# A change to a kernel

A Trainium2 kernel in raw Bass. Each change is traced through the code before it is run; then its result is given, and at the end why.

## The inputs

From the reference program:

~~~python
kernel_name = 'mk_cond_seq_d2_seqx_r4_29a394'
~~~

The reference program's inputs, by name, type and shape:

~~~text
x: float32 [16, 256, 256]
cond_2048: float32 [16, 512]
mask_BxSx1_fk1: float32 [16, 256, 1]
mask_BxS_ik0: int32 [16, 256]
L0_cond_ln_w: float32 [256]
L0_cond_ln_b: float32 [256]
L0_cond_Wq: float32 [256, 256]
L0_cond_bq: float32 [256]
L0_cond_Wk: float32 [256, 256]
L0_cond_bk: float32 [256]
L0_cond_Wv: float32 [256, 256]
L0_cond_bv: float32 [256]
L0_cond_W_emb: float32 [512, 512]
L0_cond_b_emb: float32 [512]
L0_cond_ln2_w: float32 [256]
L0_cond_ln2_b: float32 [256]
L0_cond_W_out: float32 [256, 256]
L0_cond_b_out: float32 [256]
L1_cond_norm_scale: float32 [256]
L1_cond_norm_bias: float32 [256]
L1_cond_Wq: float32 [256, 256]
L1_cond_bq: float32 [256]
L1_cond_Wk: float32 [256, 256]
L1_cond_bk: float32 [256]
L1_cond_Wv: float32 [256, 256]
L1_cond_bv: float32 [256]
L1_cond_film_emb_W: float32 [512, 512]
L1_cond_film_emb_b: float32 [512]
L1_cond_film_norm_scale: float32 [256]
L1_cond_film_norm_bias: float32 [256]
L1_cond_film_out_W: float32 [256, 256]
L1_cond_film_out_b: float32 [256]
~~~

## The kernel

This version passes the check below. Parts that the changes do not touch are left out, as marked.

~~~python
from contextlib import ExitStack
import concourse.bass as bass
from concourse import mybir
P = 128
ACT = mybir.ActivationFunctionType
ALU = mybir.AluOpType
F32 = mybir.dt.float32
F16 = mybir.dt.float16
I32 = mybir.dt.int32
AX_X = mybir.AxisListType.X
EPS = 1e-5
Z_SCALE = 256.0
W_SCALE = 64.0
G_SCALE = 64.0
QKV_SCALE = Z_SCALE * W_SCALE
G = 32
OUT_SCALE = G_SCALE * W_SCALE * 2.0
MASK0 = 1.0e6
MASK1 = 1.0e30
BIG = 3.0e38
COLUMNS = 14
class Item:
    def __init__(self, index, sequences, layers):
        self.index = index
        self.parity = index % 2
        self.exists = 0 <= index < sequences * layers
        self.layer = index // sequences
        self.sequence = index - self.layer * sequences
        self.first_two = index < 2
        self.starts_layer = index % sequences == 0
def two_layers(nc, x, cond_t, mask0_row, mask1_row, mask0_col, mask1_col, identity, indicators,
               columns, rows, w_in, w_emb, w_out, out):
    B, S, D = x.shape
    L = w_in.shape[0]
    TE = w_emb.shape[1]
    T, C, EC = S // P, D // P, TE // P
    DH = (32, 16)
    HEADS = [D // d for d in DH]
    HC = [P // d for d in DH]
    N = T * D
    W = 3 * D
    LAST = B * L
    SCALE_ON_DVE, SHIFT_ON_DVE = LAST - 2, LAST - 2
# ... lines 44 to 50 stand in the diff
    x_dram = x.rearrange("b (t p) f -> p b t f", p=P)
    out_dram = out.rearrange("b (t p) f -> p b t f", p=P)
    mask_dram = nc.dram_tensor("mask_rows", (L, B, S), F32, kind="Internal").ap()
    film_dram = nc.dram_tensor("film_rows", (L, 4 * B, P), F32, kind="Internal").ap()
    ctx = ExitStack()
    with ctx:
        def sb(name, shape, dt=F32):
            return ctx.enter_context(nc.sbuf_tensor(name, shape, dt))
        def pair(name, shape, dt=F32):
            return [sb(f"{name}{i}", shape, dt) for i in range(2)]
        def bank(name, banks=1):
            return ctx.enter_context(nc.psum_tensor(name, [P, banks * BANK], F32))
        def sem(name):
            return ctx.enter_context(nc.semaphore(name))
        x_all = sb("x_all", [P, B * N])
        ident = sb("ident", [P, P])
        head_ind = sb("head_ind", [P, sum(HC)])
        block_mask = [None, sb("block_mask1", [P, P])]
        col = sb("col", [P, L * COLUMNS])
        w_raw = [sb(f"w_raw{l}", [P, C * W]) for l in range(L)]
        wo_raw = [sb(f"wo_raw{l}", [P, C * D]) for l in range(L)]
        bo = 2 * D
        wemb = [sb(f"wemb{l}", [P, EC * 2 * D]) for l in range(L)]
        row_b = [sb(f"row_b{l}", [P, 3 * D]) for l in range(L)]
        w_hi = [sb(f"w_hi{l}", [P, C * W], F16) for l in range(L)]
        w_lo = [sb(f"w_lo{l}", [P, C * W], F16) for l in range(L)]
        lnw = [sb(f"lnw{l}", [P, C]) for l in range(L)]
        wo_hi = [sb(f"wo_hi{l}", [P, C * D], F16) for l in range(L)]
        wo_lo = [sb(f"wo_lo{l}", [P, C * D], F16) for l in range(L)]
        fold = [sb(f"fold{l}", [P, C * P]) for l in range(L)]
        kb = [sb(f"kb{l}", [P, C * P]) for l in range(L)]
        qv_row = sb("qv_row", [P, 2 * D])
        bias_row, bias_ones = sb("bias_row", [1, 2 * D]), sb("bias_ones", [1, P])
        cond = sb("cond", [P, EC * B])
        cond_s = sb("cond_s", [P, EC * G])
        film_parts, part_sum = sb("film_parts", [P, 2 * D]), sb("part_sum", [P, B])
        cond_tanh_half = sb("cond_tanh_half", [P, EC * B])
        film = [sb(f"film{l}", [P, 4 * B]) for l in range(L)]
        film_col = [sb(f"film_col{l}", [P, 4 * B]) for l in range(L)]
        film_row = [sb(f"film_row{l}", [4 * B, P]) for l in range(L)]
        v_mask = [sb(f"v_mask{l}", [P, B * T]) for l in range(L)]
        m0c = sb("m0c", [P, B * T])
        m1c = sb("m1c", [P, B * T], I32)
        m0r = sb("m0r", [B, S])
# ... lines 95 to 153 left out
        g_turned, gt_made = map(sem, ("g_turned", "gt_made"))
# ... lines 155 to 165 left out
        y_done, y_rsum_ready, y_n_ready, y_bn, y_stats_ready = map(
            sem, ("y_done", "y_rsum_ready", "y_n_ready", "y_bn", "y_stats_ready"))
        y_ve_ready, y_rstd_ready, y_z_ready, h_half_ready, h_half_late, h_late = map(
            sem, ("y_ve_ready", "y_rstd_ready", "y_z_ready", "h_half_ready", "h_half_late", "h_late"))
        h_ready, th_ready, g_ready, g_hi_ready, g_lo_ready = map(
            sem, ("h_ready", "th_ready", "g_ready", "g_hi_ready", "g_lo_ready"))
        x_plus_ready, o_done, x_new, out_out = map(sem, ("x_plus_ready", "o_done", "x_new", "out_out"))
        block = ctx.enter_context(nc.Block())
        def item(front, back):
            return Item(front - back, B, L)
        def at(j):
            return Item(j, B, L)
        def do(operation, a, *rest):
            if a.exists:
                operation(a, *rest)
# ... lines 181 to 206 left out
        def out_bank(a):
            late = (ps_eo[:, :], ps_k[:, :], ps_eq[:, :], ps_y[:, 0:BANK], ps_y[:, BANK:2 * BANK])
            return late[(a.index - LAST_OUTS) % len(late)] if a.index >= LAST_OUTS else ps_eo[:, :]
# ... lines 210 to 214 left out
        def _(sp):
# ... lines 216 to 271 left out
            def turn_g_high(a):
                j, p = a.index, a.parity
                sp.wait_ge(g_hi_ready, j + 1)
                if not a.first_two:
                    sp.wait_ge(o_done, j - 1)
                sp.dma_start_transpose(gt_hi[p][:, :].rearrange("p (m r) -> p m r", r=P), g_hi[p][:, :])\
                  .then_inc(gt_hi_in[p], 16)
            def turn_g_low(a):
                j, p = a.index, a.parity
                sp.wait_ge(g_lo_ready, j + 1)
                if not a.first_two:
                    sp.wait_ge(o_done, j - 1)
                sp.dma_start_transpose(gt_lo[p][:, :].rearrange("p (m r) -> p m r", r=P), g_lo[p][:, :])\
                  .then_inc(gt_lo_in[p], 16)
            def store(a):
                if a.layer == L - 1:
                    sp.wait_ge(x_new, a.index + 1)
                    sp.dma_start(out_dram[:, a.sequence:a.sequence + 1],
                                 sequence_of(a).rearrange("p (a t f) -> p a t f", a=1, t=T)).then_inc(out_out, 16)
            def first_steps():
                load_column_terms()
                load_k_weights()
                load_masks()
                load_qv_weights()
                store_mask_rows()
                load_bias_rows()
                mask_row(at(0))
                mask_row(at(1))
                mask_row(at(2))
                mask_row(at(3))
                store_film_rows(0)
                film_rows_of(at(0))
                turn_z_low(at(4))
                turn_z_high(at(4))
                mask_row(at(4))
                film_rows_of(at(1))
                turn_z_low(at(5))
                turn_z_high(at(5))
                mask_row(at(5))
                film_rows_of(at(2))
                mask_row(at(6))
                turn_z_low(at(6))
                turn_z_high(at(6))
                turn_g_high(at(0))
                turn_g_low(at(0))
                mask_row(at(7))
                film_rows_of(at(3))
                turn_g_high(at(1))
                turn_z_low(at(7))
                turn_z_high(at(7))
                turn_g_low(at(1))
                film_rows_of(at(4))
                turn_z_low(at(8))
                turn_z_high(at(8))
                mask_row(at(8))
                film_rows_of(at(5))
                turn_g_low(at(2))
                turn_g_high(at(2))
                turn_z_low(at(9))
                turn_z_high(at(9))
            def step(s):
                do(film_rows_of, item(s, 10))
                do(mask_row, item(s, 7))
# ... lines 335 to 342 stand in the diff
                store(at(25))
                store(at(26))
                store(at(27))
                store(at(28))
                store(at(29))
                store(at(30))
                store(at(31))
            first_steps()
            for s in range(16, 43):
                step(s)
            last_steps()
            sp.wait_ge(out_out, 16 * B)
        @block.scalar
        def _(act):
            def load(tile, source, sem):
                act.dma_start(tile, source).then_inc(sem, 16)
            def load_chunked(tile, source, chunks, sem):
                load(tile[:, :].rearrange("p (c n) -> p c n", c=chunks), source.rearrange("(c p) n -> p c n", p=P), sem)
            def load_sequences(first, n, sem):
                load(x_all[:, first * N:(first + n) * N].rearrange("p (a t f) -> p a t f", a=n, t=T),
                     x_dram[:, first:first + n], sem)
            def load_group(i):
                load_sequences(*X_GROUPS[i], x_in[i])
            def load_identity():
                load(ident[:, :], identity, ident_in)
            def load_indicators():
                load(head_ind[:, :], indicators, const_in)
            def exp_table():
                act.wait_ge(consts_made, 1)
                nc.scalar.activation(act_first[:, :], neg_half[:, :], ACT.Exp)
            def load_embedding(l, c):
                load(wemb[l][:, c * 2 * D:(c + 1) * 2 * D], w_emb[l, c * P:(c + 1) * P, :], wemb_in[l])
            def load_out_weights(l):
                load_chunked(wo_raw[l], w_out[l], C, wo_in[l])
            def load_in_weights(l):
                load_chunked(w_raw[l], w_in[l], C, wqv_in[l])
            def load_rows(l):
                load(row_b[l][:, :], rows[l].partition_broadcast(P), rows_in[l])
            def load_cond():
                load(cond[:, :], cond_t, cond_in)
                load(m0c[:, :], mask0_col, cond_in)
                load(m1c[:, :], mask1_col, cond_in)
            def cond_half_tanh():
                act.wait_ge(cond_in, 48)
                nc.scalar.activation(cond_tanh_half[:, :], cond[:, :], ACT.Tanh, scale=0.5).then_inc(cond_tanh, 1)
            def k_weights_high(l):
                for c in range(C):
                    act.wait_ge(wk_full, C * l + c + 1)
                    w = slice(c * W, c * W + D)
                    nc.scalar.activation(w_hi[l][:, w], w_raw[l][:, w], ACT.Copy).then_inc(wk_high, 1)
            def qv_weights_high(l):
                for c in range(C):
                    act.wait_ge(wqv_full, C * l + c + 1)
                    w = slice(c * W + D, (c + 1) * W)
                    nc.scalar.activation(w_hi[l][:, w], w_raw[l][:, w], ACT.Copy).then_inc(wqv_high, 1)
            def out_weights_high(l):
                act.wait_ge(wo_in[l], 16)
                nc.scalar.activation(wo_hi[l][:, :], wo_raw[l][:, :], ACT.Copy, scale=W_SCALE).then_inc(wo_hi_made, 1)
            def film_parts_copy(l):
                act.wait_ge(film_parts_done, l + 1)
                if l:
                    act.wait_ge(film_done, l)
                nc.scalar.activation(film_parts[:, :], film_part_rows, ACT.Copy).then_inc(film_parts_in, 1)
            def film_rows(l):
                act.wait_ge(film_turned_done, l + 1)
                nc.scalar.activation(film_row[l][:, :], film_turned, ACT.Copy).then_inc(film_row_ready, 1)
            def x_normalise(a):
                j, p = a.index, a.parity
                act.wait_ge(x_shift_ready, j + 1)
                if not a.first_two:
                    act.wait_ge(*z_read(j - 2))
                for t in range(T):
                    last = nc.scalar.activation(part(z[p], t), part(sequence_of(a), t), ACT.Identity,
                                                scale=x_rstd[p][:, t:t + 1], bias=x_shift[p][:, t:t + 1])
                last.then_inc(z_ready, 1)
            def z_high(a):
                j, p = a.index, a.parity
                act.wait_ge(z_ready, j + 1)
                if j - 2 >= EARLY:
                    act.wait_ge(zt_hi_in[p], z_landed(j - 2))
                    act.wait_ge(*z_read(j - 2))
                nc.scalar.activation(z_hi[p][:, :], z[p][:, :], ACT.Identity, bias=z_plus[:, 0:1]).then_inc(z_hi_ready, 1)
            def turned_z_high(a):
                j, p = a.index, a.parity
                act.wait_ge(z_turned, j + 1)
                if not a.first_two:
                    act.wait_ge(k_done, j - 1)
                    for t in range(T):
# ... lines 431 to 437 stand in the diff
                act.wait_ge(k_neg_ready, j + 1)
                if not a.first_two:
                    act.wait_ge(ekr_done, j - 1)
                    act.wait_ge(k_rsum_ready, j - 1)
                for c in range(C):
                    last = nc.scalar.activation(part(ek[p], c), part(k_neg[p], c), ACT.Exp, scale=-1.0,
                                                bias=k_neg_max[p][:, c:c + 1], accum_out=k_sum[p][:, c:c + 1])
                last.then_inc(ek_ready, 1)
            def scale_exp_k(a):
                if a.layer == 1:
                    j, p = a.index, a.parity
                    act.wait_ge(k_rsum_ready, j + 1)
                    for c in range(C):
                        last = nc.scalar.activation(part(ek[p], c), part(ek[p], c), ACT.Copy, scale=k_rsum[p][:, c:c + 1])
                    last.then_inc(ek_scaled, 1)
            def exp_k_turned(a):
                j, p = a.index, a.parity
                act.wait_ge(ekr_done, j + 1)
                if not a.first_two:
                    act.wait_ge(att_done, j - 1)
                nc.scalar.activation(ek_row[p][:, :], ps_eo[:, :], ACT.Copy).then_inc(ek_row_ready, 1)
            def v_masked(a, t):
                j, p = a.index, a.parity
                act.wait_ge(qv_done[t], j + 1)
                if a.index == 0:
                    act.wait_ge(vmask_made, 1)
                if not a.first_two:
                    act.wait_ge(att_done, j - 1)
                m = t * B + a.sequence
                nc.scalar.activation(part(v[p], t), ps_qv[:, t * BANK + D:(t + 1) * BANK], ACT.Copy,
                                     scale=v_mask[a.layer][:, m:m + 1]).then_inc(v_ready[t], 1)
            def exp_q(a):
                j, p = a.index, a.parity
                act.wait_ge(q_sub_ready, j + 1)
                if not a.first_two:
                    act.wait_ge(eqt_done, j - 1)
                nc.scalar.activation(eq[p][:, :], q_sub[p][:, :], ACT.Exp, scale=1.0 / QKV_SCALE).then_inc(eq_ready, 1)
            def exp_q_turned(a):
                j, p = a.index, a.parity
                act.wait_ge(eqt_done, j + 1)
                if not a.first_two:
                    act.wait_ge(y_done, j - 1)
                nc.scalar.activation(eq_t[p][:, :], ps_eq[:, :], ACT.Copy).then_inc(eq_t_ready, 1)
            def half_tanh(a):
# ... lines 482 to 485 left out
                elif j <= LATE:
# ... lines 487 to 490 left out
            def g_high(a):
                j, p = a.index, a.parity
                act.wait_ge(g_ready, j + 1)
                if not a.first_two:
                    act.wait_ge(gt_hi_in[p], 8 * (j - p))
                    act.wait_ge(g_lo_ready, j - 1)
                nc.scalar.activation(g_hi[p][:, :], ps_g[:, :], ACT.Copy, scale=G_SCALE).then_inc(g_hi_ready, 1)
            def first_steps():
# ... lines 499 to 568 left out
                g_high(at(0))
# ... lines 570 to 578 left out
                g_high(at(1))
# ... lines 580 to 591 left out
                g_high(at(2))
# ... lines 593 to 598 left out
            def step(s):
                do(exp_q, item(s, 6))
                if s == 17:
                    qv_weights_high(1)
                do(half_tanh, item(s, 9))
                do(v_masked, item(s, 5), 1)
                do(scale_exp_k, item(s, 5))
                if s == 15:
                    film_parts_copy(1)
                do(exp_q_turned, item(s, 6))
                if s == 19:
                    film_rows(1)
                do(g_high, item(s, 9))
                do(x_normalise, item(s, 2))
                do(z_high, item(s, 2))
                do(exp_k_turned, item(s, 5))
                do(exp_k, item(s, 4))
                do(v_masked, item(s, 4), 0)
                if s == 16:
                    k_weights_high(1)
                if s == 12:
                    out_weights_high(1)
            def last_steps():
                exp_q(at(28))
                half_tanh(at(25))
                v_masked(at(29), 1)
                g_high(at(25))
                exp_q_turned(at(28))
                scale_exp_k(at(29))
                exp_k_turned(at(29))
                exp_k(at(30))
                half_tanh(at(26))
                v_masked(at(30), 0)
                exp_q(at(29))
                v_masked(at(30), 1)
                scale_exp_k(at(30))
                g_high(at(26))
                exp_q_turned(at(29))
                exp_q(at(30))
                half_tanh(at(27))
                exp_k(at(31))
                exp_q_turned(at(30))
                exp_k_turned(at(30))
                scale_exp_k(at(31))
                v_masked(at(31), 1)
                v_masked(at(31), 0)
                exp_k_turned(at(31))
# ... lines 646 to 657 stand in the diff
            for s in range(12, 34):
                step(s)
            last_steps()
        @block.gpsimd
        def _(pool):
            pool.wait_ge(consts_made, 1)
            def indicators_in_place():
                pool.wait_ge(const_in, 16)
                first = 0
                for l in range(L):
                    for p in range(2):
                        sums = att_e[l][p][:, :].rearrange("p (c h e) -> p c h e", c=C, e=DH[l] + 1)[:, :, :, DH[l]]
                        for c in range(C):
                            last = pool.tensor_copy(sums[:, c, :], head_ind[:, first:first + HC[l]])
                    first += HC[l]
                last.then_inc(ind_made, 1)
            def k_weights_low(l):
                for c in range(C):
                    pool.wait_ge(wk_high, C * l + c + 1)
                    w = slice(c * W, c * W + D)
                    last = pool.tensor_tensor(w_lo[l][:, w], w_raw[l][:, w], w_hi[l][:, w], ALU.subtract)
                last.then_inc(wk_ready[l], 1)
            def qv_weights_low(l):
                for c in range(C):
                    pool.wait_ge(wqv_high, C * l + c + 1)
                    w = slice(c * W + D, (c + 1) * W)
                    last = pool.tensor_tensor(w_lo[l][:, w], w_raw[l][:, w], w_hi[l][:, w], ALU.subtract)
                last.then_inc(wqv_ready[l], 1)
            def x_variance(a):
                if a.index >= X_VAR_ON_DVE:
                    j = a.index
                    pool.wait_ge(x_stats_ready, j + 1)
                    pool.wait_ge(x_rstd_ready, j - 1)
                    x_variance_of(a, pool).then_inc(x_ve_ready, 1)
            def x_power(a):
                j, p = a.index, a.parity
                pool.wait_ge(*varied(j))
                if not a.first_two:
                    pool.wait_ge(z_ready, j - 1)
                pool.tensor_tensor(x_rstd[p][:, :], x_ve[p][:, :], neg_half[:, :], ALU.pow).then_inc(x_rstd_ready, 1)
            def y_power(a):
                j, p = a.index, a.parity
                pool.wait_ge(y_ve_ready, j + 1)
                if not a.first_two:
# ... lines 702 to 834 left out
        def _(dve):
# ... lines 836 to 929 left out
            def x_statistics(a):
# ... lines 931 to 933 left out
                if a.layer == 1:
                    dve.wait_ge(x_new, j - B + 1)
# ... lines 936 to 1042 left out
            def y_sums(a):
                _, sums, r = y_views(a)
                if not a.first_two:
                    dve.wait_ge(y_n_ready, a.index - 1)
                dve.wait_ge(y_done, a.index + 1)
                vec.reciprocal(r, sums).then_inc(y_rsum_ready, 1)
            def y_divide(a):
# ... lines 1050 to 1055 left out
                vec.tensor_tensor(y_n[p][:, :].rearrange("p (t h d) -> p t h d", t=T, d=DH[l]), y,
                                  r.unsqueeze(3).to_broadcast([P, T, HEADS[l], DH[l]]), ALU.mult).then_inc(y_n_ready, 1)
            def y_statistics(a):
                j, p = a.index, a.parity
                dve.wait_ge(y_n_ready, j + 1)
# ... lines 1061 to 1100 left out
            def gate(a):
                j, p = a.index, a.parity
                dve.wait_ge(th_ready, j + 1)
                g = z[p][:, :] if j >= LATE else ps_g[:, :]
                if j - 2 >= LATE:
                    dve.wait_ge(g_turned, j - LATE - 1)
                vec.scalar_tensor_tensor(g, ps_g[:, :], 1.0, h[p][:, :], ALU.add, ALU.mult).then_inc(g_ready, 1)
            def g_low(a):
                j, p = a.index, a.parity
                dve.wait_ge(g_hi_ready, j + 1)
                if not a.first_two:
                    dve.wait_ge(gt_lo_in[p], 8 * (j - p))
                vec.scalar_tensor_tensor(g_lo[p][:, :], ps_g[:, :], G_SCALE, g_hi[p][:, :], ALU.mult, ALU.subtract)\
                   .then_inc(g_lo_ready, 1)
            def residual(a):
                j, p = a.index, a.parity
                dve.wait_ge(o_done, j + 1)
                dve.wait_ge(x_plus_ready, j + 1)
                vec.scalar_tensor_tensor(sequence_of(a), out_bank(a), 1.0 / OUT_SCALE, sequence_of(a),
                                         ALU.mult, ALU.add).then_inc(x_new, 1)
            constants()
            def first_steps():
# ... lines 1123 to 1214 left out
                g_low(at(0))
# ... lines 1216 to 1224 left out
                g_low(at(1))
# ... lines 1226 to 1236 left out
                z_low(at(8))
                k_sums(at(6))
                y_aggregate(at(4))
            def step(s):
                do(att_scale, item(s, 5))
                do(y_variance, item(s, 6))
                if s > B + 4:
                    do(x_offset, item(s, 1))
                if s == 8:
                    k_weights(1)
                if s == 22:
                    out_weights_low(1)
                if s == 16:
                    film_columns(1)
                do(gate, item(s, 8))
                do(q_maximum, item(s, 4))
                if s <= B + 4:
                    do(x_offset, item(s, 1))
                if s == 8:
                    qv_bias_row(1)
                do(residual, item(s, 10))
                do(q_shift, item(s, 4))
                do(g_low, item(s, 8))
                do(k_shift, item(s, 3))
                do(y_sums, item(s, 5))
                do(x_statistics, item(s, 0))
                do(y_divide, item(s, 5))
                do(x_aggregate, item(s, 0))
                do(y_statistics, item(s, 5))
                if s == 9:
                    qv_weights(1)
                do(k_sums, item(s, 3))
                do(y_aggregate, item(s, 5))
                do(z_low, item(s, 1))
            def last_steps():
                y_variance(at(29))
                gate(at(27))
                q_maximum(at(31))
                att_scale(at(30))
                q_shift(at(31))
                g_low(at(27))
                residual(at(25))
                att_scale(at(31))
# ... lines 1280 to 1286 stand in the diff
                y_aggregate(at(30))
                y_divide(at(31))
                y_variance(at(30))
                film_scale(at(30))
                y_statistics(at(31))
                gate(at(29))
                y_aggregate(at(31))
# ... lines 1294 to 1300 stand in the diff
                residual(at(28))
                gate(at(31))
                residual(at(29))
                residual(at(30))
                residual(at(31))
            first_steps()
            for s in range(10, 35):
                step(s)
            last_steps()
        @block.tensor
        def _(pe):
            mm, turn = nc.tensor.matmul, nc.tensor.transpose
            PARTS_BEFORE_QV_ROWS = (0, 1)
            Y_BEFORE_PARTS = (0, 9)
            FILMS_BEFORE_K_ROWS = (0, 1)
            TURNS_BEFORE_K_ROWS = (0, 1)
            K_ROWS_BEFORE_FILM = (1, 2)
            TURNS_BEFORE_FILM = (0, 1)
            FILMS_BEFORE_TURN = (1, 2)
            K_ROWS_BEFORE_TURN = (1, 2)
            Y_BEFORE_K_ROWS = (0, 3)
            Y_BEFORE_QV_ROWS = (0, 3)
            Y_BEFORE_FILM = (0, 11)
            Y_BEFORE_TURN = (0, 13)
            def k_weight_rows(l):
                pe.wait_ge(wk_in[0] if l == 0 else wqv_in[l], 16)
                pe.wait_ge(fold_ready, l + 1)
                if l == 0:
                    pe.wait_ge(ident_in, 16)
                else:
                    pe.wait_ge(wk_full, C * l)
                if FILMS_BEFORE_K_ROWS[l]:
                    pe.wait_ge(film_made, FILMS_BEFORE_K_ROWS[l])
                if TURNS_BEFORE_K_ROWS[l]:
                    pe.wait_ge(film_row_ready, TURNS_BEFORE_K_ROWS[l])
                if Y_BEFORE_K_ROWS[l]:
                    pe.wait_ge(y_n_ready, Y_BEFORE_K_ROWS[l])
                for c in range(C):
                    mm(k_weight_row, part(fold[l], c, P), w_raw[l][:, c * W:c * W + D], start=(c == 0), stop=False)
                for d in range(C):
                    last = mm(part(k_weight_row, d, P), part(kb[l], d, P), ident[:, :], start=False, stop=(d == C - 1))
                last.then_inc(k_rows_done, 1)
            def qv_weight_rows(l):
                pe.wait_ge(wqv_in[l], 16)
# ... lines 1345 to 1349 left out
                if Y_BEFORE_QV_ROWS[l]:
                    pe.wait_ge(y_n_ready, Y_BEFORE_QV_ROWS[l])
# ... lines 1352 to 1359 left out
            def film_products(l):
# ... lines 1361 to 1368 left out
                if Y_BEFORE_PARTS[l]:
                    pe.wait_ge(y_n_ready, Y_BEFORE_PARTS[l])
                for c in range(EC):
                    last = mm(film_part_rows[c * G:(c + 1) * G], cond_s[:, c * G:(c + 1) * G],
                              wemb[l][:, c * 2 * D:(c + 1) * 2 * D], start=True, stop=True, tile_position=(0, c * G))
                last.then_inc(film_parts_done, 1)
            def film_part_sums(l):
                pe.wait_ge(film_parts_in, l + 1)
                pe.wait_ge(part_sum_made, 1)
                if K_ROWS_BEFORE_FILM[l]:
                    pe.wait_ge(wk_full, C * K_ROWS_BEFORE_FILM[l])
                if TURNS_BEFORE_FILM[l]:
                    pe.wait_ge(film_row_ready, TURNS_BEFORE_FILM[l])
                elif l:
                    pe.wait_ge(film_made, l)
                if Y_BEFORE_FILM[l]:
                    pe.wait_ge(y_n_ready, Y_BEFORE_FILM[l])
                for e in range(2 * C):
                    last = mm(film_sums[:, e * B:(e + 1) * B], film_parts[:, e * P:(e + 1) * P], part_sum[:, :],
                              start=True, stop=True)
                last.then_inc(film_done, 1)
            def turn_film(l):
                pe.wait_ge(film_col_ready, l + 1)
                if l == 0:
                    pe.wait_ge(ident_in, 16)
                if FILMS_BEFORE_TURN[l]:
                    pe.wait_ge(film_made, FILMS_BEFORE_TURN[l])
                if K_ROWS_BEFORE_TURN[l]:
                    pe.wait_ge(wk_full, C * K_ROWS_BEFORE_TURN[l])
                if Y_BEFORE_TURN[l]:
                    pe.wait_ge(y_n_ready, Y_BEFORE_TURN[l])
                turn(film_turned, film_col[l][:, :], ident[:, :]).then_inc(film_turned_done, 1)
            def turn_z(a):
                j, p = a.index, a.parity
                pe.wait_ge(z_ready, j + 1)
                if j == 0:
                    pe.wait_ge(ident_in, 16)
                else:
                    pe.wait_ge(zt_lo_made, j)
                for t in range(T):
                    for c in range(C):
                        n = t * D + c * P
                        last = turn(ps_g[:, n:n + P], z[p][:, n:n + P], ident[:, :])
                last.then_inc(z_turned, 1)
            def turn_g(a):
                j, p = a.index, a.parity
                pe.wait_ge(g_ready, j + 1)
                if j - 2 < LATE:
# ... lines 1417 to 1422 stand in the diff
                        last = turn(turned_g_bank(a)[:, n:n + P], z[p][:, n:n + P], ident[:, :])
                last.then_inc(g_turned, 1)
            def wait_for_turned_z(a):
                j, p = a.index, a.parity
                if j < EARLY:
                    pe.wait_ge(zt_hi_made, j + 1)
                    pe.wait_ge(zt_lo_made, j + 1)
                else:
                    pe.wait_ge(zt_hi_in[p], z_landed(j))
                    pe.wait_ge(zt_lo_in[p], z_landed(j))
            def project_k(a):
                j, p, l = a.index, a.parity, a.layer
                wait_for_turned_z(a)
                if a.starts_layer:
                    pe.wait_ge(wk_ready[l], 1)
                if j > 0:
                    pe.wait_ge(k_neg_ready, j)
                for d in range(C):
                    n = 0
                    for c in range(C):
                        for w, zz in ((w_hi, zt_hi), (w_hi, zt_lo), (w_lo, zt_hi)):
                            last = mm(part(ps_k, d).rearrange("p (t s) -> p t s", t=T),
                                      w[l][:, c * W + d * P:c * W + (d + 1) * P],
                                      zz[p][:, :].rearrange("p (t c s) -> p t c s", t=T, c=C)[:, :, c, :],
                                      start=(n == 0), stop=(n == 3 * C - 1))
                            n += 1
                last.then_inc(k_done, 1)
            def project_qv(a, t):
                j, p, l = a.index, a.parity, a.layer
                wait_for_turned_z(a)
                if a.starts_layer:
                    pe.wait_ge(wqv_ready[l], 1)
                if j > 0:
                    pe.wait_ge(q_sub_ready, j)
                n = 0
                for c in range(C):
                    for zz, w in ((zt_hi, w_hi), (zt_hi, w_lo), (zt_lo, w_hi)):
                        last = mm(part(ps_qv, t, BANK), zz[p][:, (t * C + c) * P:(t * C + c + 1) * P],
                                  w[l][:, c * W + D:(c + 1) * W], start=(n == 0), stop=(n == 3 * C - 1))
                        n += 1
                last.then_inc(qv_done[t], 1)
            def turn_exp_k(a, bank_before):
                j, p = a.index, a.parity
                if a.layer == 0:
                    pe.wait_ge(ek_ready, j + 1)
                else:
                    pe.wait_ge(ek_scaled, j - B + 1)
                if bank_before.exists:
                    pe.wait_ge(x_new, bank_before.index + 1)
                elif j > 0:
                    pe.wait_ge(ek_row_ready, j)
                for t in range(T):
                    for c in range(C):
                        last = turn(ps_eo[:, t * D + c * P:t * D + (c + 1) * P],
                                    ek[p][:, c * S + t * P:c * S + (t + 1) * P], ident[:, :])
                last.then_inc(ekr_done, 1)
            def out_products(a):
                j, p, l = a.index, a.parity, a.layer
                pe.wait_ge(gt_hi_in[p], 8 * (j - p) + 16)
                pe.wait_ge(gt_lo_in[p], 8 * (j - p) + 16)
                for t in range(T):
                    n = 0
                    for c in range(C):
                        for gg, w in ((gt_hi, wo_hi), (gt_hi, wo_lo), (gt_lo, wo_hi)):
                            last = mm(part(out_bank(a), t), gg[p][:, (t * C + c) * P:(t * C + c + 1) * P], part(w[l], c),
                                      start=(n == 0), stop=(n == 3 * C - 1))
                            n += 1
                last.then_inc(o_done, 1)
            def project_out(a, bank_before):
                j, l = a.index, a.layer
                if a.starts_layer:
                    pe.wait_ge(wo_ready, l + 1)
                if bank_before.exists:
                    pe.wait_ge(ek_row_ready, bank_before.index + 1)
                else:
                    pe.wait_ge(x_new, j)
                out_products(a)
            def project_last_out(a):
                j, l = a.index, a.layer
                late = j - LAST_OUTS
                if late == 0:
# ... lines 1504 to 1519 stand in the diff
                                  start=(c == 0), stop=(c == C - 1))
                last.then_inc(o_done, 1)
            def turn_exp_q(a, bank_before):
                j, p = a.index, a.parity
                pe.wait_ge(eq_ready, j + 1)
                if bank_before.exists:
                    pe.wait_ge(att_e_ready, bank_before.index + 1)
                elif j > 0:
                    pe.wait_ge(eq_t_ready, j)
                for c in range(C):
                    for t in range(T):
                        last = turn(ps_eq[:, c * S + t * P:c * S + (t + 1) * P],
                                    eq[p][:, t * D + c * P:t * D + (c + 1) * P], ident[:, :])
                last.then_inc(eqt_done, 1)
            def attend(a, bank_before):
                j, p, l = a.index, a.parity, a.layer
                pe.wait_ge(ek_row_ready, j + 1)
                for t in range(T):
                    pe.wait_ge(v_ready[t], j + 1)
                if bank_before.exists:
                    pe.wait_ge(eq_t_ready, bank_before.index + 1)
                elif j > 0:
                    pe.wait_ge(att_e_ready, j)
                left, right = (ek_row, v) if l == 0 else (v, ek_row)
                for c in range(C):
                    for t in range(T):
                        for u in range(P // G):
                            tile = slice(t * D + c * P + u * G, t * D + c * P + (u + 1) * G)
                            last = mm(ps_eq[u * G:(u + 1) * G, c * G:(c + 1) * G], left[p][:, tile], right[p][:, tile],
                                      start=(t == 0), stop=(t == T - 1), tile_position=(0, u * G))
                last.then_inc(att_done, 1)
            def attention_out(a):
                j, p, l = a.index, a.parity, a.layer
                E = HC[l] * (DH[l] + 1)
                pe.wait_ge(eq_t_ready, j + 1)
                pe.wait_ge(att_e_ready, j + 1)
                if j == 0:
                    pe.wait_ge(ind_made, 1)
                else:
                    pe.wait_ge(y_n_ready, j)
                for n in range(L):
                    if j == Y_BEFORE_K_ROWS[n]:
                        pe.wait_ge(wk_full, C * (n + 1))
# ... lines 1563 to 1640 left out
                project_k(at(8))
                attention_out(at(6))
                turn_exp_k(at(7), at(1))
                project_qv(at(8), 0)
                project_qv(at(8), 1)
                attend(at(7), at(6))
                project_out(at(2), at(7))
                turn_exp_q(at(7), at(7))
                project_k(at(9))
                attention_out(at(7))
                turn_exp_k(at(8), at(2))
                project_qv(at(9), 0)
                project_out(at(3), at(8))
                attend(at(8), at(7))
                project_qv(at(9), 1)
                turn_exp_q(at(8), at(8))
            def step(s):
                do(project_k, item(s, 3))
                do(attention_out, item(s, 5))
                do(turn_exp_k, item(s, 4), item(s, 10))
                do(project_qv, item(s, 3), 0)
                if s == 17:
                    turn_film(1)
                if s == 15:
                    film_part_sums(1)
                do(attend, item(s, 4), item(s, 5))
                do(project_qv, item(s, 3), 1)
                if s == 13:
                    film_products(1)
                do(project_out, item(s, 9), item(s, 4))
                do(turn_exp_q, item(s, 4), item(s, 4))
            def last_steps():
                project_k(at(31))
                attention_out(at(29))
                turn_exp_k(at(30), at(24))
                turn_exp_q(at(30), at(-1))
                project_qv(at(31), 1)
                project_qv(at(31), 0)
                turn_exp_k(at(31), at(-1))
                attend(at(30), at(30))
                project_last_out(at(25))
                attend(at(31), at(-1))
                attention_out(at(30))
                turn_exp_q(at(31), at(31))
# ... lines 1685 to 1693 stand in the diff
            first_steps()
            for s in range(13, 34):
                step(s)
            last_steps()
def kernel(**inputs):
    import numpy as np
    import concourse.bacc as bacc
    from concourse.bass_utils import run_bass_kernel_spmd as run
    f = {n: np.asarray(a) for n, a in inputs.items()}
    P, B, S = 128, f["x"].shape[0], f["x"].shape[1]
    names = [dict(lw="L0_cond_ln_w", lb="L0_cond_ln_b", q="L0_cond_Wq", bq="L0_cond_bq", k="L0_cond_Wk", bk="L0_cond_bk",
                  v="L0_cond_Wv", bv="L0_cond_bv", e="L0_cond_W_emb", be="L0_cond_b_emb", l2w="L0_cond_ln2_w",
                  l2b="L0_cond_ln2_b", o="L0_cond_W_out", bo="L0_cond_b_out"),
             dict(lw="L1_cond_norm_scale", lb="L1_cond_norm_bias", q="L1_cond_Wq", bq="L1_cond_bq", k="L1_cond_Wk",
                  bk="L1_cond_bk", v="L1_cond_Wv", bv="L1_cond_bv", e="L1_cond_film_emb_W", be="L1_cond_film_emb_b",
                  l2w="L1_cond_film_norm_scale", l2b="L1_cond_film_norm_bias", o="L1_cond_film_out_W",
                  bo="L1_cond_film_out_b")]
    def column(a):
        return a.reshape(-1, P).T
    def head_indicators():
        return np.concatenate([np.arange(P)[:, None] // d == np.arange(P // d)[None, :] for d in (32, 16)], 1)
    arrays = {
        "x": f["x"],
        "cond_t": f["cond_2048"].T.reshape(-1, P, B).transpose(1, 0, 2).reshape(P, -1),
        "mask0_row": f["mask_BxSx1_fk1"].reshape(B, S),
        "mask1_row": f["mask_BxS_ik0"],
        "mask0_col": f["mask_BxSx1_fk1"].reshape(B, S // P, P).transpose(2, 1, 0).reshape(P, -1),
        "mask1_col": f["mask_BxS_ik0"].reshape(B, S // P, P).transpose(2, 1, 0).reshape(P, -1),
        "identity": np.eye(P, dtype=np.float32),
        "indicators": head_indicators().astype(np.float32),
        "columns": np.concatenate([np.concatenate([column(f[n[i]]) for i in ("lw", "lb", "bk", "be", "l2w", "l2b")], 1)
                                   for n in names], 1),
        "rows": np.stack([np.concatenate([f[n[i]] for i in ("bq", "bv", "bo")]) for n in names]),
        "w_in": np.stack([np.concatenate([f[n[i]] for i in ("k", "q", "v")], 1) for n in names]),
        "w_emb": np.stack([f[n["e"]] for n in names]),
        "w_out": np.stack([f[n["o"]] for n in names]),
    }
    arrays = {n: np.ascontiguousarray(a) for n, a in arrays.items()}
    nc = bacc.Bacc("TRN2", target_bir_lowering=False, num_devices=1)
    aps = {n: nc.dram_tensor(f"in_{n}", a.shape, mybir.dt.from_np(a.dtype), kind="ExternalInput").ap()
           for n, a in arrays.items()}
    out = nc.dram_tensor("out_0", f["x"].shape, F32, kind="ExternalOutput").ap()
    two_layers(nc, out=out, **aps)
    r = run(nc, [{f"in_{n}": a for n, a in arrays.items()}], core_ids=[0])
    return r.results[0]["out_0"]
~~~

## The check

Each version is built for the chip and then run in the instruction-level simulator with its race detector on. The run must end, and the outputs must be finite and agree with the reference within bounds. A version can fail by a data race, a semaphore race, a deadlock, NaN or inf, wrong values, a read of memory that it has not written, or a refusal by the build. The simulator fills memory that was never written with NaN and refuses most reads of bytes that still belong to an earlier tile.

## Change 1, to the kernel above

~~~diff
--- before.py
+++ after.py
@@ -44,7 +44,7 @@
     LAST_OUTS = LAST - 7
     X_VAR_ON_DVE = 4
     EARLY = 4
-    LATE = LAST - 2
+    LATE = LAST - 4
     X_GROUPS = tuple((i, 1) for i in range(4)) + tuple((i, 2) for i in range(4, B, 2))
     BANK = 512
     assert T == 2 and C == 2 and L == 2
@@ -335,8 +335,9 @@
                 if s == 24:
                     store_film_rows(1)
                 do(store, item(s, 18))
-                do(turn_g_high, item(s, 13))
-                do(turn_g_low, item(s, 13))
+                if s - 13 < LATE:
+                    do(turn_g_high, item(s, 13))
+                    do(turn_g_low, item(s, 13))
                 do(turn_z_high, item(s, 6))
                 do(turn_z_low, item(s, 6))
             def last_steps():
@@ -431,7 +432,10 @@
                         act.wait_ge(qv_done[t], j - 1)
                 nc.scalar.activation(zt_hi[p][:, :], ps_g[:, :], ACT.Identity, bias=z_plus[:, 0:1]).then_inc(zt_hi_made, 1)
             def turned_g(a):
-                act.wait_ge(g_turned, a.index - LATE + 1)
+                j = a.index
+                act.wait_ge(g_turned, j - LATE + 1)
+                if j - 2 >= LATE:
+                    act.wait_ge(o_done, j - 1)
                 nc.scalar.activation(gt[a.parity], turned_g_bank(a), ACT.Copy, scale=G_SCALE * W_SCALE).then_inc(gt_made, 1)
             def exp_k(a):
                 j, p = a.index, a.parity
@@ -646,12 +650,12 @@
                 g_high(at(27))
                 half_tanh(at(28))
                 exp_q(at(31))
-                g_high(at(28))
                 exp_q_turned(at(31))
                 half_tanh(at(29))
-                g_high(at(29))
                 half_tanh(at(30))
                 half_tanh(at(31))
+                turned_g(at(28))
+                turned_g(at(29))
                 turned_g(at(30))
                 turned_g(at(31))
             first_steps()
@@ -1280,7 +1284,6 @@
                 gate(at(28))
                 y_sums(at(30))
                 y_divide(at(30))
-                g_low(at(28))
                 y_statistics(at(30))
                 residual(at(26))
                 y_sums(at(31))
@@ -1294,7 +1297,6 @@
                 residual(at(27))
                 y_variance(at(31))
                 film_scale(at(31))
-                g_low(at(29))
                 film_shift(at(30))
                 gate(at(30))
                 film_shift(at(31))
@@ -1417,6 +1419,8 @@
                     pe.wait_ge(q_sub_ready, LAST)
                     for t in range(T):
                         pe.wait_ge(v_ready[t], LAST)
+                else:
+                    pe.wait_ge(gt_made, j - LATE - 1)
                 for t in range(T):
                     for c in range(C):
                         n = t * D + c * P
@@ -1504,16 +1508,17 @@
                     pe.wait_ge(ek_row_ready, LAST)
                 elif late == 1:
                     pe.wait_ge(k_neg_ready, LAST)
-                elif late == 2:
+                else:
                     pe.wait_ge(att_e_ready, LAST)
                     pe.wait_ge(eq_t_ready, LAST)
-                else:
-                    pe.wait_ge(y_n_ready, LAST)
                 out_products(a)
             def project_turned_out(a):
                 j, p, l = a.index, a.parity, a.layer
                 pe.wait_ge(gt_made, j - LATE + 1)
-                pe.wait_ge(x_new, j - 4)
+                if j - 5 >= LAST_OUTS:
+                    pe.wait_ge(x_new, j - 4)
+                else:
+                    pe.wait_ge(y_n_ready, LAST)
                 for t in range(T):
                     for c in range(C):
                         last = mm(part(out_bank(a), t), gt[p][:, (t * C + c) * P:(t * C + c + 1) * P], part(wo_raw[l], c, D),
@@ -1685,9 +1690,11 @@
                 project_last_out(at(26))
                 attention_out(at(31))
                 project_last_out(at(27))
-                project_last_out(at(28))
+                turn_g(at(28))
+                project_turned_out(at(28))
+                turn_g(at(29))
+                project_turned_out(at(29))
                 turn_g(at(30))
-                project_last_out(at(29))
                 turn_g(at(31))
                 project_turned_out(at(30))
                 project_turned_out(at(31))
~~~

### Trace

**Step 1, the hunks in order.**
- `LATE` goes from LAST-2 to LAST-4. The DVE film instructions of the last two items and the seven late output items suggest B = 16, so LAST = 32, LAST_OUTS = 25 and LATE moves from 30 to 28.
- SP step: `turn_g_high` and `turn_g_low` run only if s-13 < 28.
- `turned_g`: new wait on `o_done` before `gt[parity]` is rewritten.
- ACT: `g_high(28)` and `g_high(29)` go; `turned_g(28)` and `turned_g(29)` arrive.
- DVE: `g_low(28)` and `g_low(29)` go.
- PE `turn_g`: new `else` wait on `gt_made`.
- `project_last_out`: only the late 0, 1 and 2 cases remain. `project_turned_out`: waits on `x_new` or on `y_n_ready`.
- PE tail: items 28 and 29 become turn and product pairs.

**Step 2, is any item dropped or done twice?** SP steps 16 to 42 give g items 3 to 29; the guard keeps 3 to 27. ACT steps end at s=33 with `g_high(24)`, and the tail has 25, 26 and 27. DVE steps end at s=34 with `g_low(26)`, and the tail has 27. `out_products` through `project_last_out` covers 25, 26 and 27. Items 28 to 31 each have one gate, `turn_g`, `turned_g` and `project_turned_out`. All counts match.

**Step 3, does a wait need a removed increment?** `g_hi_ready` and `g_lo_ready` now end at 28. `g_low(27)` waits `g_hi_ready` 28. `half_tanh` has `elif j <= LATE`, whose body is left out. If it waits for `g_lo_ready` j, item 28 asks for 28, which `g_low(27)` supplies; items 29 and up take the other branch. In the old code the boundary was item 30, after the last `g_low(29)`: the same relation. `gt_hi_in` and `gt_lo_in` are awaited last by `out_products(27)`: 8*26+16 = 224, which is 14 odd items (1 to 27) at 16 each. Met.

**Step 4, gate(28) writes z[0]: who still reads it?** z[0] last held item 30. `z_low(30)` is in DVE step 31, before the tail. `z_high(30)` is in ACT step 32; gate(28) waits `th_ready` 29, raised by `half_tanh(28)` in the ACT tail. The Trainium skill's PSUM page states that ScalarE and VectorE queues are strict FIFO and that attached increments fire on completion, so `z_high(30)` has finished. z[1] and gate(29) have the same shape: `z_high(31)` in ACT step 33, `th_ready` 30. Printed `turn_z` uses serve early items only, and the late z go by DMA from other buffers.

**Step 5, gate(30) overwrites z[0] that turn_g(28) reads.** `if j - 2 >= LATE` is now live: gate(30) waits `g_turned` 30-28-1 = 1, and gate(31) waits 2. Those are `turn_g(28)` and `turn_g(29)`. Ordered.

**Step 6, ps_g.** `half_tanh(29)` overwrites the bank that gate(28) reads. `g_high(28)` and `g_low(28)` are gone, so the only reader is gate(28). The else branch of `half_tanh` is left out; it served item 31 after gate(30) in the passing code, where the preceding item likewise had no `g_low`.

**Step 7, turned_g_bank.** Its body is left out. `turn_g` waits for `q_sub_ready` 32 and both `v_ready` 32, which are the readers of `ps_qv`. One turned item is T*D = 512 fp32, one bank. For 30, the new wait is `gt_made` 30-28-1 = 1, so `turned_g(28)` has read; for 31 it is 2. These waits fit two banks chosen by parity. Nothing printed fixes the index, so this remains unseen. `turn_g(29)` and `turned_g(28)` would then use different banks.

**Step 8, gt[p].** `turned_g(30)` waits `g_turned` 3 and `o_done` 29: the products of item 28 have read gt[0]. `turned_g(31)` waits `o_done` 30. PE matmuls complete in program order, so count 29 is `project_turned_out(28)`. The allocation of `gt` is left out; the first write, `turned_g(28)`, follows `half_tanh(31)`, so attention and film work is over, and `g_turned` 1 puts it after `project_last_out(27)`.

**Step 9, output banks.** Index minus 25, mod 5: 25 eo, 26 k, 27 eq, 28 y0, 29 y1, 30 eo, 31 k. For 28 and 29, j-5 is 23 and 24, below 25, so `y_n_ready` 32 is awaited: `y_divide(31)` has read ps_y. For 30, `x_new` 26 is `residual(25)`; for 31, `x_new` 27 is `residual(26)`. Item 27 waits `att_e_ready` and `eq_t_ready` 32, the readers of `ps_eq`. Each bank is free when written.

**Step 10, can the tail deadlock?** PE blocks in `project_turned_out(28)` on `gt_made` 1. ACT issues `turned_g(28)` only after `half_tanh(31)`, so the chain needs following.
- `half_tanh(31)` needs gate(30) and `film_shift(31)`, both on DVE.
- gate(30) needs `g_turned` 1 from `turn_g(28)`, which PE does before it blocks. Before it on DVE stands `residual(27)`, which needs `o_done` 28, also already done.
- `film_shift(31)` precedes `residual(28)`, so DVE does not need item 28's product for it.
- Then `turned_g(28)`, `project_turned_out(28)` and `o_done` 29 follow; `residual(28)` passes.
- gate(31) needs `g_turned` 2. PE does `turn_g(29)` after product 28, with `g_ready` 30 already met. It passes.
- PE waits in product 29 for `gt_made` 2; ACT `turned_g(29)` needs `g_turned` 2. It passes.
- `turn_g(30)` and `turn_g(31)` need `g_ready` 31 and 32. ACT then needs `g_turned` 3 and 4 with `o_done` 29 and 30, all present. Products 30 and 31, residuals and stores follow.

No cycle.

**Step 11, before that, exp_q_turned(31).** It stands ahead of `half_tanh(29)` and needs `eqt_done` 32. PE does `turn_exp_q(31, ...)` before `project_last_out(26)`, and that needs `eq_ready` 32 from `exp_q(31)`, earlier on ACT. It clears.

**Step 12, scale and legality.** `gt` carries 64*64 = 4096 and `wo_raw` is unscaled; g carries a factor 2 from (tanh+1) on half of h's product, giving OUT_SCALE = 8192. Items 28 and 29 are in layer 1, as 30 and 31 are, so `wo_raw[1]` serves the same form. fp32 products lose nothing against the split fp16 pairs. The film switch uses `SCALE_ON_DVE` and `SHIFT_ON_DVE`, still LAST-2, so film work does not shift with LATE.

**Step 13, weighing.** No fault follows from printed lines. The riskiest new access is gate(30)'s rewrite of z[0] under `turn_g(28)`, closed by `dve.wait_ge(g_turned, j - LATE - 1)`; next is the second use of the turned banks, closed by `pe.wait_ge(gt_made, j - LATE - 1)`. The residual risk is in unseen uses of LATE and in the place of `gt`. The forecast is a pass.

Verdict before the run: it passes the check (chance of passing: 84 in 100).

### Result

The version passed the check.

## Why change 1 passed

A near version failed with a data race:

~~~text
RaceCondition: Single-core race (core 0)
WRITE(z1) without proper synchronization with prior op READ(z1) which is PE instruction #2060, but this WRITE is only synchronized with PE instructions through #2059.
Prior Instruction I-7482 :  PE Matmult wait:S[v1_ready]>=32 out=[dt.float32@ps_qv_set+512:[[1024, 128], [1, 128]]] in=[dt.float32@ident_set:[[128, 128], [1, 128]], dt.float32@z1_set:[[512, 128], [1, 128]]] start_tensor_calc=True stop_tensor_calc=True is_transpose=True tile_size=(128, 128) tile_position=(0, 0) 
[cut]
~~~

From that version to this one:

~~~diff
--- before.py
+++ after.py
@@ -1693,7 +1693,7 @@
                 turn_g(at(28))
                 project_turned_out(at(28))
-                turn_g(at(30))
                 turn_g(at(29))
                 project_turned_out(at(29))
+                turn_g(at(30))
                 turn_g(at(31))
                 project_turned_out(at(30))
~~~

The likeliest place to break was the reuse of `z[p]`. Now that `LATE` is 28, `gate(at(31))` overwrites z1 while `turn_g(at(29))` may still have to read it. The code guards this with `dve.wait_ge(g_turned, j - LATE - 1)`, which for item 31 waits for 31 - 28 - 1 = 2.

`g_turned` is a count and names no item. Count 2 means "item 29 turned" only if item 29 is among PE's first two turns, as when PE turns 28 and then 29. This version does so: `turn_g(at(28))`, `turn_g(at(29))`, `turn_g(at(30))`, `turn_g(at(31))`.

The near version put `turn_g(at(30))` ahead of `turn_g(at(29))`. Count 2 then came from item 30, whose source is z0. The message shows a PE transpose, #2060, that reads z1 with `wait:S[v1_ready]>=32`, and a write of z1 synchronised only through #2059. That wait stands in the `j - 2 < LATE` branch, so the read is item 29's. #2059 is then the last transpose of item 30. The message does not name the writer; it is likely `gate(at(31))`.

The rule comes from the code and the message: the count reached must include the read being protected. The PSUM page adds that matmuls complete in program order.

The trace in hindsight. The forecast was right. Step 5 decided it: `g_turned` 1 and 2 are `turn_g(28)` and `turn_g(29)`. It did not say that this rests on PE's call order, though steps 8 and 10 use that order.

Recounted: 31 - 28 - 1 = 2; 8*26 + 16 = 224 = 14*16; banks (30 - 25) % 5 = 0 and (31 - 25) % 5 = 1.

Steps 3, 6 and 10 rest on the left-out body of `half_tanh`, step 7 on `turned_g_bank`, and step 8 on the allocation of `gt`. The message shows item 29 written at `ps_qv_set+512`, which supports a bank chosen by parity. The pass settles those doubts for the check; the chip was not run.

To carry over. When a buffer's rewrite is guarded by a counting semaphore computed from the item index, and a change extends the guarded items or reorders the calls, check that the engine raises the count in index order, so that the awaited value includes the read of that same buffer.
